# A change to a kernel

A Trainium2 kernel in raw Bass. Each change is traced through the code before it is run; then its result is given, and at the end why.

## The inputs

From the reference program:

~~~python
kernel_name = 'mk_xattn_ffn_d4_seqx_r8_2db85e'
~~~

The reference program's inputs, by name, type and shape:

~~~text
x: float32 [8, 256, 128]
ctx_1024: float32 [8, 512, 128]
fside_1x1xSxS2_0: float32 [1, 1, 256, 512]
mask_Bx1xSxS2_ik1: int32 [8, 1, 256, 512]
mask_BxS2_ik0: int32 [8, 512]
L0_xattn_Wq: float32 [128, 128]
L0_xattn_bq: float32 [128]
L0_xattn_Wk: float32 [128, 128]
L0_xattn_bk: float32 [128]
L0_xattn_Wv: float32 [128, 128]
L0_xattn_bv: float32 [128]
L0_xattn_Wo: float32 [128, 128]
L0_xattn_bo: float32 [128]
L0_ffn_gate_w: float32 [128, 8]
L0_ffn_w1: float32 [8, 128, 512]
L0_ffn_w2: float32 [8, 512, 128]
L1_xattn_Wq: float32 [128, 128]
L1_xattn_Wk: float32 [128, 128]
L1_xattn_Wv: float32 [128, 128]
L1_xattn_Wo: float32 [128, 128]
L1_ffn_ln_w: float32 [128]
L1_ffn_Wg: float32 [128, 8]
L1_ffn_bg: float32 [8]
L1_ffn_W1a: float32 [8, 128, 512]
L1_ffn_b1a: float32 [8, 512]
L1_ffn_W1b: float32 [8, 128, 512]
L1_ffn_b1b: float32 [8, 512]
L1_ffn_W2: float32 [8, 512, 128]
L1_ffn_b2: float32 [8, 128]
L2_xattn_ln_gamma: float32 [128]
L2_xattn_ln_beta: float32 [128]
L2_xattn_w_q: float32 [128, 1024]
L2_xattn_w_kv: float32 [128, 2048]
L2_xattn_w_out: float32 [1024, 128]
L2_xattn_b_out: float32 [128]
L2_xattn_gate: float32 [1]
L2_ffn_gate_w: float32 [128, 8]
L2_ffn_gate_b: float32 [8]
L2_ffn_w1: float32 [8, 128, 512]
L2_ffn_b1: float32 [8, 512]
L2_ffn_w2: float32 [8, 512, 128]
L2_ffn_b2: float32 [8, 128]
L3_xattn_wq: float32 [128, 16, 8]
L3_xattn_wk: float32 [128, 16, 8]
L3_xattn_wv: float32 [128, 16, 8]
L3_xattn_wo: float32 [16, 8, 128]
L3_ffn_W_base: float32 [128, 128]
L3_ffn_b_base: float32 [128]
L3_ffn_W_enc: float32 [8, 128, 32]
L3_ffn_b_enc: float32 [8, 32]
L3_ffn_W_dec: float32 [8, 32, 128]
L3_ffn_b_dec: float32 [8, 128]
L3_ffn_W_down: float32 [8, 128, 64]
L3_ffn_b_down: float32 [8, 64]
L3_ffn_W_up: float32 [8, 64, 128]
L3_ffn_b_up: float32 [8, 128]
L3_ffn_connected_idx: int32 [8]
~~~

## The kernel

This version passes the check below. Parts that the changes do not touch are left out, as marked.

~~~python
from contextlib import ExitStack
import numpy as np
import concourse.bass as bass
from concourse import mybir
F32 = mybir.dt.float32
BF16 = mybir.dt.bfloat16
I32 = mybir.dt.int32
ALU = mybir.AluOpType
ACT = mybir.ActivationFunctionType
AX = mybir.AxisListType
P = 128
B, S, D = 8, 256, 128
S2 = 512
QC, KC = S // P, S2 // P
TILES = B * QC
TOK = B * S
KTOK = B * S2
# ... lines 18 to 20 left out
def wait(eng, sem, value):
    if isinstance(value, int) and value <= 0:
        return
    eng.wait_ge(sem, value)
class Phase:
    def __init__(self, nc, name):
        self.nc, self.name, self.stack, self.sems = nc, name, ExitStack(), []
    def sb(self, name, shape, dt=F32):
        return self.stack.enter_context(self.nc.sbuf_tensor(f"{self.name}_{name}", shape, dt))
# ... lines 30 to 42 left out
        self.eng, self.sem, self.n = eng, sem, 0
# ... lines 44 to 51 left out
HEADS = 16
# ... lines 53 to 60 left out
def setup_phase(nc, core, dram):
    ph = Phase(nc, "setup")
    ctx = ph.sb("ctx", [P, KTOK // P, D])
    x_in, ctx_in, made, cleared, tr, cp, filled, rows_in = (ph.sem(n) for n in (
# ... lines 65 to 135 left out
def looped(eng, count, body):
    body(0)
    with eng.Fori(1, count) as it:
        body(it)
def project_phase(nc, core, dram, layer, held):
    ph = Phase(nc, f"proj{layer}")
# ... lines 142 to 341 left out
            dve.sem_inc(s["normed"], 1)
# ... lines 343 to 375 left out
UNIT = 8
UNITS = B * HEADS // UNIT
RING = 4
GROUP = 4
LAST = UNITS + 3
def core_phase(nc, core, dram, layer, held):
    ph = Phase(nc, f"core{layer}")
# ... lines 383 to 386 left out
    pT = [ph.sb(f"pT{g}", [P, GROUP, KC, S]) for g in range(2)]
# ... lines 388 to 391 left out
    mT = [ph.sb(f"mT{u}", [3 * UNIT, S], BF16) for u in range(2)]
    uT = [ph.sb(f"uT{g}", [P, S]) for g in range(2)]
    rec = ph.sb("rec", [P, QC, HEADS])
# ... lines 395 to 404 left out
    A, Bk, C, Dk, M = core.ps[0:2], core.ps[2:4], core.ps[4], core.ps[5:7], core.ps[7]
    SH, NO = 7, 3
    def steps(eng, step):
        for n in range(RING):
            step(n, n, 0)
        with eng.Fori(1, UNITS // RING) as it:
            for n in range(RING):
                step(it * RING + n, n, it)
        for n in range(UNITS, LAST):
            step(n, n % RING, n // RING)
    def has(n, lag):
        return not isinstance(n, int) or 0 <= n - lag < UNITS
    with nc.Block() as block:
        @block.sync
        def _(sp):
            sp.wait_ge(s["zeroed"], 2 * RING)
            def load(n, r, q):
                hf = r % 2
                b = q * 2 + r // 2
                wait(sp, s["pv"], q * (2 * RING) + (2 * r - 2 * (RING - 1)))
                h = slice(hf * UNIT, hf * UNIT + UNIT)
                sp.dma_start(ks[r][0:USED, :, :], core.kd[:, h, bass.ds(b * S2, S2)]).then_inc(s[f"in{r}"], 16)
                sp.dma_start(qs[r][0:USED, :, :], core.qd[:, h, bass.ds(b * S, S)]).then_inc(s[f"in{r}"], 16)
                sp.dma_start(vs[r][:, :, :, :], core.vd[bass.ds(b, 1), :, :, h, :].rearrange("o p k h d -> (o p) k h d")
                             ).then_inc(s[f"in{r}"], 16)
                if masked and hf == 0:
                    sp.dma_start(mrow[r // 2][:, :, :], core.mrd[bass.ds(b, 1)].rearrange("o p q k -> (o p) q k")
                                 ).then_inc(s[f"mrow_in{r // 2}"], 16)
                if masked and hf == 1:
                    sp.dma_start(mcol[r // 2][:, :, :], core.mcd[bass.ds(b, 1)].rearrange("o p k q -> (o p) k q")
                                 ).then_inc(s[f"mcol_in{r // 2}"], 16)
            def step(n, r, it):
                if not isinstance(n, int) or RING - 1 <= n < UNITS - 1:
                    load(n + 1, (r + 1) % RING, it + 1 if r == RING - 1 else it)
                if has(n, 1):
                    u, r1 = (r - 1) % 2, (r - 1) % RING
                    sp.wait_ge(s["m_cp"], n)
                    for i in range(3):
                        sp.dma_start(qs[r1][SHIFT_ROW + i:SHIFT_ROW + i + 1, :, :], mT[u][i * UNIT:i * UNIT + UNIT, :]
                                     ).then_inc(s[f"shift_in{r1}"], 16)
# ... lines 445 to 459 left out
        def _(pe):
            def step(n, r, it):
                r2, r3 = (r - 2) % RING, (r - 3) % RING
                q2 = it - (1 if r < 2 else 0)
                for j in range(UNIT):
# ... lines 465 to 471 left out
                    if has(n, 2):
# ... lines 473 to 476 left out
                        for hf in range(2):
                            wait(pe, s["exped"], n * 16 + (2 * j + hf - 1 - 32))
                            for k in range(2):
                                kc, o = 2 * hf + k, Bk[hf][:, k * S:k * S + S]
# ... lines 481 to 495 left out
                    if j in (1, 5):
                        lag, g, rr = (3, 1, r3) if j == 1 else (2, 0, r2)
                        if has(n, lag):
# ... lines 499 to 501 left out
                            for k in range(KC):
                                for i in range(GROUP):
                                    ins = pe.matmul(C[32 * i:32 * i + DH + 1, 0:S], vs[rr][:, k, g * GROUP + i, :],
                                                    pT[g][:, i, k, :], start=(k == 0), stop=(k == KC - 1),
                                                    skip_group_check=True)
# ... lines 507 to 518 left out
                    if r % 2 == 0 and has(n, 3):
                        bt = it * 2 + (r - 4) // 2
# ... lines 521 to 534 left out
        def _(act):
            def step(n, r, it):
                for j in range(UNIT):
                    if has(n, 2):
                        g = j // GROUP
                        if j % GROUP == 0:
                            wait(act, s["pv"], n * 2 + (g + 1 - 6))
                        for hf in range(2):
                            act.wait_ge(s["s2"], n * 16 + (2 * j + hf + 1 - 32))
                            act.activation(pT[g][:, j % GROUP, 2 * hf:2 * hf + 2, :],
                                           Bk[hf][:, :].rearrange("p (k q) -> p k q", k=2), ACT.Exp).then_inc(s["exped"], 1)
                    if j == 3 and has(n, 1):
                        u = (r - 1) % 2
                        act.wait_ge(s["m_tr"], n)
                        r3 = (r - 3) % RING
                        wait(act, s[f"shift_in{r3}"], it * 48 + (48 if r == 3 else 0))
                        act.activation(mT[u][:, :], M[0:3 * UNIT, 0:S], ACT.Copy).then_inc(s["m_cp"], 1)
                    if j in (1, 5):
                        lag, g = (3, 1) if j == 1 else (2, 0)
                        if has(n, lag):
                            G = n * 2 + (g - 2 * lag)
                            act.wait_ge(s["pv"], G + 1)
                            wait(act, s["u_tr"], G - 1)
                            act.activation(uT[g][:, :], C[:, 0:S], ACT.Copy).then_inc(s["u_cp"], 1)
                    if j == 5 and r % 2 == 0 and has(n, 3):
                        bt = it * 2 + (r - 4) // 2
                        act.wait_ge(s["a_tr"], bt + 1)
                        act.activation(attT[:, :], M[:, 0:S], ACT.Copy).then_inc(s["a_cp"], 1)
            steps(act, step)
        @block.vector
        def _(dve):
# ... lines 566 to 579 left out
                dve.sem_inc(s["m3_ready"], 1)
            def step(n, r, it):
                for j in range(UNIT):
                    if has(n, 0):
                        u = r % 2
                        if masked and j == 0 and u == 0:
                            dve.wait_ge(s[f"mrow_in{r // 2}"], it * 16 + 16)
                        for q in range(QC):
                            dve.wait_ge(s["s1"], n * 16 + (2 * j + q + 1))
                            if masked or biased:
                                dve.sem_inc(s["seen"], 1)
                            if masked or biased:
                                other = mrow[r // 2][:, q, :] if masked else held.frow[:, q, :]
                                dve.tensor_tensor_reduce(junk[:, q, :], A[q][:, :], other, 1.0, -3.4e38, ALU.add, ALU.max,
                                                         mx[u][:, q, j:j + 1]).then_inc(s["maxed"], 1)
                            else:
                                dve.tensor_reduce(mx[u][:, q, j:j + 1], A[q][:, :], AX.X, ALU.max).then_inc(s["maxed"], 1)
                    if j == 3 and r % 2 == 0 and has(n, 3):
                        bt = it * 2 + (r - 4) // 2
                        dve.wait_ge(s["u_tr"], bt * 4 + 4)
                        wait(dve, s["a_tr"], bt)
                        for q in range(QC):
                            d = Dk[q][:, :].rearrange("p (h c) -> p h c", c=32)
                            dve.reciprocal(rec[:, q, :], d[:, :, DH:DH + 1].rearrange("p h c -> p (h c)")
                                           ).then_inc(s["norm_ch"], 1)
                        dve.wait_ge(s["norm_ch"], bt * 2 + 2)
                        for q in range(QC):
                            d = Dk[q][:, :].rearrange("p (h c) -> p h c", c=32)
                            ins = dve.tensor_tensor(att[:, q, :].rearrange("p (h c) -> p h c", h=HEADS), d[:, :, 0:DH],
                                                    bc_last(rec[:, q, :], DH), ALU.mult)
                        ins.then_inc(s["normed"], 1)
                    if j == 7 and r % 2 == 0 and has(n, 3):
                        bt = it * 2 + (r - 4) // 2
                        dve.wait_ge(s["wo"], bt + 1)
                        xb = core.xs[:, bass.ds(bt * QC, QC), :]
                        dve.tensor_tensor(xb, M[:, 0:S].rearrange("p (q d) -> p q d", q=QC), xb, ALU.add).then_inc(s["added"], 1)
                if has(n, 0):
                    shift(n, r % 2, it)
# ... lines 618 to 620 left out
    held = Core()
    with ExitStack() as ctx:
        held.wo = ctx.enter_context(nc.sbuf_tensor(f"wo{layer}", [P, D], F32))
# ... lines 624 to 628 left out
EXPERTS = 8
# ... lines 630 to 636 left out
def gate_phase(nc, core, dram, layer, held):
    ph = Phase(nc, f"gate{layer}")
# ... lines 639 to 645 left out
    tot, rec = ph.sb("tot", [P, TILES]), ph.sb("rec", [P, TILES])
# ... lines 647 to 658 left out
    with nc.Block() as block:
        @block.sync
        def _(sp):
            sp.dma_start(gw[:, :], dram[g_name]).then_inc(s["w_in"], 16)
            if layer:
                sp.dma_start(gb[:, :], rows(dram[b_name])).then_inc(s["w_in"], 16)
                sp.dma_start(b2[:, :], dram[f"L{layer}_ffn_b2"]).then_inc(s["w_in"], 16)
            if layer == 1:
                sp.dma_start(lnw[:, :], rows(dram["L1_ffn_ln_w"])).then_inc(s["w_in"], 16)
# ... lines 668 to 670 left out
        def _(pool):
            pool.memset(tri[:, :, :], 1.0).then_inc(s["made"], 1)
            pool.wait_ge(s["made"], 1)
            pool.affine_select(out=tri[:, :, :], in_=tri[:, :, :], compare_op=ALU.is_ge, fill=0.0, base=-1,
                               pattern=[[1, EXPERTS], [-1, EXPERTS]], channel_multiplier=0).then_inc(s["made"], 1)
# ... lines 676 to 679 left out
        def _(pe):
# ... lines 681 to 685 left out
            pe.wait_ge(s["normed"], 1)
            for t in range(4):
                wait(pe, s["xT_cp"], t - 1)
                for k in range(4):
                    ins = pe.transpose(core.ps[4 + t % 2][:, k * P:k * P + P], core.xn[:, 4 * t + k, :], core.ident[:, :])
                ins.then_inc(s["xT"], 1)
            pe.wait_ge(s["xT_cp"], 4)
            pe.wait_ge(s["w_in"], 16 * w_count)
# ... lines 694 to 697 left out
            if layer:
                pe.wait_ge(s["weighed"], 1)
                for t in range(4):
                    wait(pe, s["wT_cp"], t - 1)
                    for k in range(4):
                        ins = pe.transpose(core.ps[4 + t % 2][0:EXPERTS, k * P:k * P + P], held.we[:, 4 * t + k, :], core.ident[:, :])
                    ins.then_inc(s["wT"], 1)
                for t in range(4):
                    pe.wait_ge(s["wT_cp"], t + 1)
# ... lines 707 to 712 left out
        def _(act):
# ... lines 714 to 717 left out
            for t in range(4):
                act.wait_ge(s["xT"], t + 1)
                act.activation(core.xnT[:, t * 512:t * 512 + 512], core.ps[4 + t % 2][:, :], ACT.Copy).then_inc(s["xT_cp"], 1)
            act.wait_ge(s["shifted"], 1)
            act.activation(pr[:, :, :], lg[:, :, :], ACT.Exp).then_inc(s["exped"], 1)
            if layer:
                for t in range(4):
                    act.wait_ge(s["wT"], t + 1)
                    act.activation(weT[:, t * 512:t * 512 + 512], core.ps[4 + t % 2][0:EXPERTS, :], ACT.Copy
                                   ).then_inc(s["wT_cp"], 1)
        @block.vector
        def _(dve):
            chain = Chain(dve, s["ch"])
            layer_norm(dve, s["pw_go"], s["pw_done"], chain, core, (xc, sq, st), 0)
            if layer == 1:
                dve.wait_ge(s["w_in"], 16 * w_count)
                chain(dve.tensor_tensor(sq[:, :, :], core.xn[:, :, :], core.xn[:, :, :], ALU.mult))
                chain(dve.tensor_reduce(st[:, 2, :], sq[:, :, :], AX.X, ALU.add))
                dve.tensor_scalar(st[:, 3, :], st[:, 2, :], 1.0 / D, float(np.finfo(np.float32).eps), ALU.mult, ALU.add
                                  ).then_inc(s["pw_go"], 1)
                dve.wait_ge(s["pw_done"], 2)
                chain(dve.tensor_tensor(xc[:, :, :], core.xn[:, :, :], bc_last(st[:, 4, :], D), ALU.mult))
                chain(dve.tensor_tensor(core.xn[:, :, :], xc[:, :, :], over_tiles(lnw[:, :]), ALU.mult))
            dve.sem_inc(s["normed"], 1)
            dve.wait_ge(s["logits"], 1)
            dve.wait_ge(s["w_in"], 16 * w_count)
# ... lines 744 to 749 left out
            if layer:
# ... lines 751 to 754 left out
                dve.wait_ge(s["made"], 2)
# ... lines 756 to 761 left out
            dve.wait_ge(s["exped"], 1)
# ... lines 763 to 769 left out
            if layer:
                for t in range(4):
                    dve.wait_ge(s["b2_mm"], t + 1)
                    xb = core.xs[:, 4 * t:4 * t + 4, :]
# ... lines 774 to 776 left out
def experts_phase(nc, core, dram, layer, held):
    ph = Phase(nc, f"experts{layer}")
# ... lines 779 to 791 left out
    with nc.Block() as block:
        @block.sync
        def _(sp):
            for e in range(EXPERTS):
                for i, n in enumerate(in_names):
                    sp.dma_start(w1[i][:, e, :], dram[n][e]).then_inc(s[f"w_in{e}"], 16)
                sp.dma_start(w2[:, e, :, :], dram[out_name][e].rearrange("(c p) d -> p c d", p=P)).then_inc(s[f"w_in{e}"], 16)
        @block.tensor
        def _(pe):
            def turn(tb):
                for e in range(EXPERTS + 1):
                    if e < EXPERTS:
                        pe.wait_ge(s[f"w_in{e}"], 16 * n_w)
# ... lines 805 to 811 left out
                    if e > 0:
                        i = tb * EXPERTS + (e - 1)
                        wait(pe, s["added"], i * 4 - 4)
# ... lines 815 to 840 left out
        def _(dve):
            def add(tb, e):
                dve.wait_ge(s["down"], tb * (EXPERTS * 4) + (e * 4 + 4))
                wait(dve, s["added"], tb * (EXPERTS * 4) + e * 4)
                for t in range(4):
                    xt = core.xs[:, bass.ds(tb * 4 + t, 1), :].rearrange("p o d -> p (o d)")
                    w = held.we[:, bass.ds(tb * 4 + t, 1), e:e + 1].rearrange("p o e -> p (o e)")
                    dve.scalar_tensor_tensor(out=xt, in0=outs[e % 2][:, t * P:t * P + P], scalar=w, in1=xt,
                                             op0=ALU.mult, op1=ALU.add).then_inc(s["added"], 1)
            def turn(tb):
                for e in range(EXPERTS):
                    if gated:
                        for f in range(FC):
# ... lines 854 to 856 left out
                            dve.scalar_tensor_tensor(out=h[e % 2][:, f, :], in0=banks[(f * UP + 1) % 4][:, :],
                                                     scalar=held.b1[1][:, e * FC + f:e * FC + f + 1],
                                                     in1=act_a[f % 2][:, :], op0=ALU.add, op1=ALU.mult).then_inc(s["h_ready"], 1)
# ... lines 860 to 865 left out
    held = Core()
    with ExitStack() as ctx:
        held.we = ctx.enter_context(nc.sbuf_tensor(f"we{layer}", [P, TILES, EXPERTS], F32))
        held.b1 = [ctx.enter_context(nc.sbuf_tensor(f"b1_{layer}{i}", [P, EXPERTS * FC], F32)) for i in range(2)]
# ... lines 870 to 873 left out
def choose_phase(nc, core, dram, held):
    ph = Phase(nc, "choose0")
# ... lines 876 to 881 left out
    R = B * EXPERTS
# ... lines 883 to 914 left out
def routed_phase(nc, core, dram, held):
    ph = Phase(nc, "routed0")
# ... lines 917 to 927 left out
    with nc.Block() as block:
        @block.sync
        def _(sp):
            for e in range(EXPERTS):
                sp.dma_start(w1[:, e, :], dram["L0_ffn_w1"][e]).then_inc(s[f"w_in{e}"], 16)
                sp.dma_start(w2[:, e, :, :], dram["L0_ffn_w2"][e].rearrange("(c p) d -> p c d", p=P)).then_inc(s[f"w_in{e}"], 16)
        @block.gpsimd
        def _(pool):
            pool.iota(iota_i[:, :], pattern=[[1, CAP]], base=0, channel_multiplier=0).then_inc(s["made"], 1)
        @block.vector
        def _(dve):
            dve.wait_ge(s["made"], 1)
            dve.tensor_copy(iota[:, :], iota_i[:, :]).then_inc(s["made"], 1)
            dve.wait_ge(s["made"], 2)
# ... lines 942 to 957 left out
            for b in range(B):
                dve.wait_ge(s["sum"], b + 1)
                xb = core.xs[:, QC * b:QC * b + QC, :]
                dve.tensor_tensor(xb, core.ps[6 + b % 2][:, 0:S].rearrange("p (q d) -> p q d", q=QC), xb, ALU.add
                                  ).then_inc(s["added"], 1)
        @block.tensor
        def _(pe):
# ... lines 965 to 978 left out
            for p in range(PAIRS):
                for j in range(2):
                    e = 2 * p + j
                    pe.wait_ge(s[f"w_in{e}"], 32)
# ... lines 983 to 999 left out
            for b in range(B):
                wait(pe, s["added"], b - 1)
# ... lines 1002 to 1007 left out
        def _(act):
            for b in range(B):
# ... lines 1010 to 1012 left out
                for q in range(QC):
                    i = b * QC + q
                    act.wait_ge(s["back_tr"], i + 1)
                    act.activation(back[:, b, :, q * P:q * P + P], core.ps[2 + i % 2][:, :].rearrange("p (e t) -> p e t", e=PAIRS),
                                   ACT.Copy).then_inc(s["back_cp"], 1)
# ... lines 1018 to 1025 left out
    held = Core()
    with ExitStack() as ctx:
        held.we = ctx.enter_context(nc.sbuf_tensor("we0", [P, TILES, EXPERTS], F32))
        held.slot = ctx.enter_context(nc.sbuf_tensor("slot0", [P, QC, B * EXPERTS], F32))
        held.b1 = []
# ... lines 1031 to 1035 left out
def adapters_phase(nc, core, dram):
    ph = Phase(nc, "adapt3")
# ... lines 1038 to 1052 left out
    before = ph.sb("before", [P, B, AD])
    same = ph.sb("same", [P, AD, AD])
# ... lines 1055 to 1061 left out
    with nc.Block() as block:
        @block.sync
        def _(sp):
            def load(dst, src, sem="w_in"):
                sp.dma_start(dst, src).then_inc(s[sem], 16)
# ... lines 1067 to 1078 left out
        def _(pool):
            pool.iota(iota_i[:, :], pattern=[[1, AD]], base=0, channel_multiplier=0).then_inc(s["made"], 1)
            pool.memset(tri[:, :, :], 1.0).then_inc(s["made"], 1)
            pool.memset(ad[:, :, :], 1.0).then_inc(s["made"], 1)
            pool.wait_ge(s["made"], 3)
            pool.affine_select(out=tri[:, :, :], in_=tri[:, :, :], compare_op=ALU.is_ge, fill=0.0, base=-1,
                               pattern=[[1, AD], [-1, AD]], channel_multiplier=0).then_inc(s["made"], 1)
            power(pool, core, st, s["pw_go"], s["pw_done"], 0)
        @block.tensor
        def _(pe):
            pe.wait_ge(s["vec_in"], 48)
            pe.transpose(core.ps[7][:, 0:NV], vec_rows[:, :], core.ident[0:NV, 0:NV]).then_inc(s["vecT"], 1)
            pe.wait_ge(s["normed"], 1)
            for t in range(4):
                wait(pe, s["xT_cp"], t - 1)
                for k in range(4):
                    ins = pe.transpose(core.ps[4 + t % 2][:, k * P:k * P + P], core.xn[:, 4 * t + k, :], core.ident[:, :])
                ins.then_inc(s["xT"], 1)
            pe.wait_ge(s["xT_cp"], 4)
            pe.wait_ge(s["w_in"], 16 * 8)
# ... lines 1099 to 1111 left out
            pe.matmul(core.ps[6][:, 0:B * AD], core.ones[:, :], part[:, :, :], start=True, stop=True).then_inc(s["loss_mm"], 1)
# ... lines 1113 to 1124 left out
            for b in range(B):
                wait(pe, s["added"], b - 1)
                for q in range(QC):
                    o, t = core.ps[2 + b % 2][:, q * P:q * P + P], slice((b * QC + q) * P, (b * QC + q + 1) * P)
                    pe.matmul(o, core.xnT[:, t], wbase[:, :], start=True, stop=False)
# ... lines 1130 to 1134 left out
        def _(act):
            act.wait_ge(s["vecT"], 1)
            act.activation(vec[:, :], core.ps[7][:, 0:NV], ACT.Copy).then_inc(s["vec_cp"], 1)
            for t in range(4):
                act.wait_ge(s["xT"], t + 1)
                act.activation(core.xnT[:, t * 512:t * 512 + 512], core.ps[4 + t % 2][:, :], ACT.Copy).then_inc(s["xT_cp"], 1)
# ... lines 1141 to 1154 left out
            for k in range(2):
                act.activation(adT[:, 4 * k:4 * k + 4, :], core.ps[4 + k][0:AD + 1, :].rearrange("p (b t) -> p b t", b=4), ACT.Copy
                               ).then_inc(s["adT_cp"], 1)
            act.wait_ge(s["masks"], 2)
            for tb in range(TB):
                for c in range(4):
                    act.wait_ge(s["down"], tb * 4 + c + 1)
                    for k in range(2):
                        b = 2 * tb + k
                        act.activation(mid[c][:, b * S:b * S + S], core.ps[c % 2][:, k * S:k * S + S], ACT.Relu,
                                       bias=mbias[:, c, b:b + 1], scale=mask[:, c, b:b + 1]).then_inc(s["mid"], 1)
        @block.vector
        def _(dve):
            chain = Chain(dve, s["ch"])
            layer_norm(dve, s["pw_go"], s["pw_done"], chain, core, (xc, sq, st), 0)
            dve.sem_inc(s["normed"], 1)
            dve.wait_ge(s["xT_cp"], 4)
            dve.wait_ge(s["vec_cp"], 1)
            for tb in range(TB):
                for n in range(AD):
# ... lines 1175 to 1177 left out
                    dve.scalar_tensor_tensor(out=diff[n % 2][:, :], in0=core.ps[2 + n % 2][:, :], scalar=vec[:, 2 + n:3 + n],
                                             in1=core.xnT[:, tb * 512:tb * 512 + 512], op0=ALU.add, op1=ALU.subtract
                                             ).then_inc(s["diff"], 1)
            dve.wait_ge(s["w_in"], 16 * 8)
            dve.wait_ge(s["made"], 4)
            chain(dve.tensor_copy(cidx[:, :], cidx_i[:, :]))
            chain(dve.tensor_copy(iota[:, :], iota_i[:, :]))
            chain(dve.tensor_tensor(same[:, :, :], bc_last(iota[:, :], AD), over_tiles(cidx[:, :], AD), ALU.is_equal))
            dve.wait_ge(s["loss_mm"], 1)
            chain(dve.tensor_copy(loss[:, :, :], core.ps[6][:, 0:B * AD].rearrange("p (b n) -> p b n", b=B)))
            chain(dve.tensor_reduce(least[:, :], loss[:, :, :], AX.X, ALU.min))
            chain(dve.tensor_tensor(loss[:, :, :], loss[:, :, :], bc_last(least[:, :], AD), ALU.is_equal))
            four = [P, B, AD, AD]
            chain(dve.tensor_tensor(cube[:, :, :, :], loss[:, :, :].rearrange("p b (o n) -> p b o n", o=1).to_broadcast(four),
                                    tri[:, :, :].rearrange("p (b n) m -> p b n m", b=1).to_broadcast(four), ALU.mult))
            chain(dve.tensor_reduce(before[:, :, :], cube[:, :, :, :], AX.X, ALU.add))
            chain(dve.tensor_scalar(before[:, :, :], before[:, :, :], 0.0, None, ALU.is_equal))
            chain(dve.tensor_tensor(loss[:, :, :], loss[:, :, :], before[:, :, :], ALU.mult))
            chain(dve.tensor_tensor(cube[:, :, :, :], loss[:, :, :].rearrange("p b (o n) -> p b o n", o=1).to_broadcast(four),
                                    same[:, :, :].rearrange("p (b m) n -> p b m n", b=1).to_broadcast(four), ALU.mult))
            chain(dve.tensor_reduce(ad[:, :, 0:AD].rearrange("p b m -> p b m"), cube[:, :, :, :], AX.X, ALU.add))
            dve.sem_inc(s["chosen"], 1)
            for half in range(2):
                p = slice(64 * half, 64 * half + 64)
                chain(dve.tensor_copy(mask[p, :, :], ad[p, :, 0:AD].rearrange("p b (c m) -> p m c b", m=2)[:, half, :, :]))
            dve.sem_inc(s["masks"], 1)
            dve.tensor_tensor(mbias[:, :, :], mask[:, :, :], bc_last(vec[:, 2 + AD:NV], B), ALU.mult).then_inc(s["masks"], 1)
            for b in range(B):
                dve.wait_ge(s["out"], b + 1)
                xb = core.xs[:, QC * b:QC * b + QC, :]
                dve.tensor_tensor(xb, core.ps[2 + b % 2][:, 0:S].rearrange("p (q d) -> p q d", q=QC), xb, ALU.add
                                  ).then_inc(s["added"], 1)
    ph.close()
DW = 64
INNER = HEADS * DW
HP = HEADS // 2
def wide_norm_phase(nc, core, dram, held):
    ph = Phase(nc, "wnorm")
# ... lines 1216 to 1240 stand in the diff
                for k in range(4):
                    ins = pe.transpose(core.ps[4 + t % 2][:, k * P:k * P + P], core.xn[:, 4 * t + k, :], core.ident[:, :])
# ... lines 1243 to 1248 stand in the diff
                act.wait_ge(s["xT"], t + 1)
                act.activation(core.xnT[:, t * 512:t * 512 + 512], core.ps[4 + t % 2][:, :], ACT.Copy).then_inc(s["xT_cp"], 1)
        @block.vector
        def _(dve):
            chain = Chain(dve, s["ch"])
            layer_norm(dve, s["pw_go"], s["pw_done"], chain, core, (xc, sq, st), 0)
            layer_norm(dve, s["pw_go"], s["pw_done"], chain, core, (xc, sq, st), 1)
            dve.wait_ge(s["w_in"], 64)
            chain(dve.tensor_tensor(xc[:, :, :], core.xn[:, :, :], over_tiles(gamma[:, :]), ALU.mult))
            chain(dve.tensor_tensor(core.xn[:, :, :], xc[:, :, :], over_tiles(beta[:, :]), ALU.add))
            dve.sem_inc(s["normed"], 1)
            dve.wait_ge(s["tanh"], 1)
            chain(dve.tensor_scalar(bo[:, :], bo[:, :], held.tanh[:, 0:1], None, ALU.mult))
            chain(dve.tensor_tensor(core.xs[:, :, :], core.xs[:, :, :], over_tiles(bo[:, :]), ALU.add))
# ... lines 1263 to 1276 stand in the diff
    m3 = ph.sb("m3", [P, QC, 2, 3])
    mT = [ph.sb(f"mT{r}", [P, S], BF16) for r in range(R2)]
# ... lines 1279 to 1311 stand in the diff
            pool.affine_select(out=pick[:, :, :], in_=pick[:, :, :], compare_op=ALU.is_ge, fill=0.0, base=0,
                               pattern=[[-3, 2], [0, P]], channel_multiplier=1).then_inc(s["picked"], 1)
# ... lines 1314 to 1347 stand in the diff
                    pe.wait_ge(s["exped"], n * 4 - 8)
                    pe.wait_ge(s["v_cp"], n - 2)
                    wait(pe, s["normed"], n - 3)
# ... lines 1351 to 1373 stand in the diff
                        pe.wait_ge(s["m3_ready"], n)
                        wait(pe, s["q_cp"], n + 1 if has(n, 0) else N)
# ... lines 1376 to 1405 stand in the diff
                                           Bk[half][:, :].rearrange("p (c q) -> p c q", c=2), ACT.Exp).then_inc(s["exped"], 1)
                    if h == 0 and has(n, 1):
                        act.wait_ge(s["m_tr"], n)
                        wait(act, s["s2"], n * 4 - 8)
                        act.activation(mT[(k - 1) % R2][0:6, :], J[1][0:6, 0:S], ACT.Copy).then_inc(s["m_cp"], 1)
# ... lines 1411 to 1425 stand in the diff
                if has(n, 1):
                    for h in range(2):
# ... lines 1428 to 1437 stand in the diff
                    wait(dve, s["m_tr"], n - 1)
                    def link(ins, i):
                        ins.then_inc(s["shift_ch"], 1)
                        dve.wait_ge(s["shift_ch"], n * SH + (i - SH))
                    link(dve.tensor_scalar(mneg[:, :, :], m, -1.0, None, ALU.mult), 1)
                    link(dve.tensor_copy(mp[0][:, :, :], mneg[:, :, :]), 2)
                    link(dve.tensor_copy(m3[:, :, :, 0], mp[0][:, :, :]), 3)
                    link(dve.tensor_tensor(mrest[:, :, :], mneg[:, :, :], mp[0][:, :, :], ALU.subtract), 4)
                    link(dve.tensor_copy(mp[1][:, :, :], mrest[:, :, :]), 5)
# ... lines 1447 to 1469 stand in the diff
        wide_norm_phase(nc, core, dram, held)
        wide_core_phase(nc, core, dram, held)
SUBLAYERS = ("attn0", "ffn0", "attn1", "ffn1", "attn2", "ffn2", "attn3", "ffn3")
def build(nc, dram, out, phases=SUBLAYERS):
    core = Core()
    with ExitStack() as ctx:
        def sb(name, shape, dt=F32):
            return ctx.enter_context(nc.sbuf_tensor(name, shape, dt))
        core.xs, core.xn = sb("xs", [P, TILES, D]), sb("xn", [P, TILES, D])
        core.ctxT, core.xnT = sb("ctxT", [P, KTOK]), sb("xnT", [P, TOK])
        core.ident, core.identb = sb("ident", [P, P]), sb("identb", [P, P], BF16)
        core.half = sb("half", [P, TILES])
        core.ones = sb("ones", [P, P])
        core.ps = [ctx.enter_context(nc.psum_tensor(f"ps{i}", [P, 512], F32)) for i in range(8)]
        core.kd = nc.dram_tensor("k_rows", [USED, HEADS, KTOK], BF16, kind="Internal").ap()
        core.qd = nc.dram_tensor("q_rows", [USED, HEADS, TOK], BF16, kind="Internal").ap()
        core.vd = nc.dram_tensor("v_rows", [B, P, KC, HEADS, DH + 1], F32, kind="Internal").ap()
        core.mrd = nc.dram_tensor("mask_rows", [B, P, QC, S2], BF16, kind="Internal").ap()
        core.mcd = nc.dram_tensor("mask_cols", [B, P, KC, S], BF16, kind="Internal").ap()
        setup_phase(nc, core, dram)
        for ph in phases:
            if ph == "attn2":
                wide_attention(nc, core, dram)
            elif ph.startswith("attn"):
                attention(nc, core, dram, int(ph[4:]))
            elif ph in ("ffn1", "ffn2"):
                top2_ffn(nc, core, dram, int(ph[3:]))
            elif ph == "ffn0":
                routed_ffn(nc, core, dram)
            elif ph == "ffn3":
                adapters_phase(nc, core, dram)
        done = ctx.enter_context(nc.semaphore("stored"))
        with nc.Block() as block:
            @block.sync
            def _(sp):
                sp.dma_start(out.rearrange("b (q p) d -> p (b q) d", p=P), core.xs[:, :, :]).then_inc(done, 16)
# ... lines 1506 to 1512 left out
    arrays, dram = {}, {}
# ... lines 1514 to 1516 left out
        dram[name] = nc.dram_tensor(f"in_{name}", a.shape, _mybir.dt.from_np(a.dtype), kind="ExternalInput").ap()
# ... lines 1518 to 1521 left out
~~~

## The check

Each version is built for the chip and then run in the instruction-level simulator with its race detector on. The run must end, and the outputs must be finite and agree with the reference within bounds. A version can fail by a data race, a semaphore race, a deadlock, NaN or inf, wrong values, a read of memory that it has not written, or a refusal by the build. The simulator fills memory that was never written with NaN and refuses most reads of bytes that still belong to an earlier tile. The race detector takes semaphore waits and drains, with what follows from them, as order. Queue order serves between TensorE's matmuls and transposes, except in the row-tile case below; on another engine it does not order a compute instruction's write after an earlier compute instruction's read, whatever the distance. It also counts as data races, when nothing orders them, two engines on one PSUM bank and 32-partition quadrant, reads included; two matmuls from different row tiles of one tiling mode into one bank and quadrant; and two Pool instructions in which different Q7 cores both read or both write the same 16 partitions, the cores being counted from each operand's start partition. A wait on an engine's compute instruction covers its earlier compute instructions. Most reads of SBUF or PSUM bytes last written under another tensor's name are refused, padding included.

## Change 1, to the kernel above

~~~diff
--- before.py
+++ after.py
@@ -1216,25 +1216,42 @@
     xc, sq, st = ph.sb("xc", [P, TILES, D]), ph.sb("sq", [P, TILES, D]), ph.sb("st", [P, 5, TILES])
     gamma, beta, bo = ph.sb("gamma", [P, D]), ph.sb("beta", [P, D]), ph.sb("bo", [P, D])
     gate = ph.sb("gate", [P, 1])
-    names = ["w_in", "big_in", "ch", "pw_go", "pw_done", "normed", "xT", "xT_cp", "tanh"]
+    wq = ph.sb("wq", [P, INNER])
+    wT = ph.sb("wT", [P, 2, HP, P])
+    names = ["w_in", "big_in", "out_in", "ch", "pw_go", "pw_done", "normed", "xT", "xT_cp", "tanh", "wT_mm", "wT_cp", "wm_mm", "wm_cp"]
     s = {n: ph.sem(n) for n in names}
     with nc.Block() as block:
         @block.sync
         def _(sp):
+            sp.dma_start(wq[:, :], dram["L2_xattn_w_q"]).then_inc(s["big_in"], 16)
+            sp.dma_start(held.wkv[:, :], dram["L2_xattn_w_kv"]).then_inc(s["big_in"], 16)
             sp.dma_start(gamma[:, :], rows(dram["L2_xattn_ln_gamma"])).then_inc(s["w_in"], 16)
             sp.dma_start(beta[:, :], rows(dram["L2_xattn_ln_beta"])).then_inc(s["w_in"], 16)
             sp.dma_start(bo[:, :], rows(dram["L2_xattn_b_out"])).then_inc(s["w_in"], 16)
             sp.dma_start(gate[:, :], rows(dram["L2_xattn_gate"])).then_inc(s["w_in"], 16)
-            sp.dma_start(held.wq[:, :], dram["L2_xattn_w_q"]).then_inc(s["big_in"], 16)
-            sp.dma_start(held.wkv[:, :], dram["L2_xattn_w_kv"]).then_inc(s["big_in"], 16)
-            sp.dma_start(held.wout[:, :, :], dram["L2_xattn_w_out"].rearrange("(c p) d -> p c d", p=P)).then_inc(s["big_in"], 16)
-            sp.wait_ge(s["big_in"], 48)
+            sp.dma_start(held.wout[:, :, :], dram["L2_xattn_w_out"].rearrange("(c p) d -> p c d", p=P)).then_inc(s["out_in"], 16)
+            sp.wait_ge(s["out_in"], 16)
         @block.gpsimd
         def _(pool):
             power(pool, core, st, s["pw_go"], s["pw_done"], 0)
             power(pool, core, st, s["pw_go"], s["pw_done"], 1)
         @block.tensor
         def _(pe):
+            pe.wait_ge(s["big_in"], 32)
+            for t in range(2 * HP // 4):
+                wait(pe, s["wT_cp"], t - 1)
+                for k in range(4):
+                    w, p = divmod(4 * t + k, HP)
+                    ins = pe.transpose(core.ps[t % 2][:, k * P:k * P + P], (wq, held.wkv)[w][:, p * P:p * P + P], core.ident[:, :])
+                ins.then_inc(s["wT_mm"], 1)
+            pe.wait_ge(s["wT_cp"], 2 * HP // 4)
+            for t in range(2 * HP // 4):
+                wait(pe, s["wm_cp"], t - 1)
+                for k in range(4):
+                    p, h = divmod(4 * t + k, 2)
+                    d = slice(DW * h, DW * h + DW)
+                    ins = pe.matmul(core.ps[2 + t % 2][:, k * P:k * P + P], wT[d, 0, p, :], wT[d, 1, p, :], start=True, stop=True)
+                ins.then_inc(s["wm_mm"], 1)
             pe.wait_ge(s["normed"], 1)
             for t in range(4):
                 wait(pe, s["xT_cp"], t - 1)
@@ -1243,6 +1260,15 @@
                 ins.then_inc(s["xT"], 1)
         @block.scalar
         def _(act):
+            act.activation(held.ctx16[:, :], core.ctxT[:, :], ACT.Copy)
+            for t in range(2 * HP // 4):
+                act.wait_ge(s["wT_mm"], t + 1)
+                act.activation(wT[:, :, :, :].rearrange("p w n d -> p (w n d)")[:, t * 512:t * 512 + 512], core.ps[t % 2][:, :],
+                               ACT.Copy).then_inc(s["wT_cp"], 1)
+            for t in range(2 * HP // 4):
+                act.wait_ge(s["wm_mm"], t + 1)
+                act.activation(held.wm[:, 4 * t:4 * t + 4, :], core.ps[2 + t % 2][:, :].rearrange("p (h d) -> p h d", h=4),
+                               ACT.Copy, scale=DW ** -0.5).then_inc(s["wm_cp"], 1)
             act.wait_ge(s["w_in"], 64)
             act.activation(held.tanh[:, :], gate[:, :], ACT.Tanh).then_inc(s["tanh"], 1)
             for t in range(4):
@@ -1263,14 +1289,14 @@
     ph.close()
 def wide_core_phase(nc, core, dram, held):
     ph = Phase(nc, "wide")
-    R, R2 = 4, 2
-    ctxb = ph.sb("ctxb", [P, S2])
-    k32 = [ph.sb(f"k32_{r}", [P, S2]) for r in range(R)]
-    k16 = [ph.sb(f"k16_{r}", [P, S2], BF16) for r in range(R2)]
+    R, R2, TURN = 4, 2, 2 * HP
+    ctxb = [ph.sb(f"ctxb{u}", [P, S2]) for u in range(2)]
     q32 = [ph.sb(f"q32_{r}", [P, 2, S]) for r in range(R)]
     q16 = [ph.sb(f"q16_{r}", [P, 2, S], BF16) for r in range(R2)]
     v = [ph.sb(f"v{r}", [P, KC, P]) for r in range(R)]
     pT = [ph.sb(f"pT{r}", [P, 2, KC, S]) for r in range(R2)]
+    half_sum = ph.sb("half_sum", [P, 2, KC // 2, S])
+    key_sum = [ph.sb(f"key_sum{r}", [P, 2, S]) for r in range(R2)]
     mx = [ph.sb(f"mx{r}", [P, QC, 2]) for r in range(R2)]
     mneg, mrest = ph.sb("mneg", [P, QC, 2]), ph.sb("mrest", [P, QC, 2])
     mp = [ph.sb(f"mp{i}", [P, QC, 2], BF16) for i in range(2)]
@@ -1279,33 +1305,36 @@
     pick = ph.sb("pick", [P, 2, P], BF16)
     rec = ph.sb("rec", [P, S])
     un = [ph.sb(f"un{r}", [P, S]) for r in range(R2)]
-    names = ["made", "picked", "ctx_in", "k_mm", "k_cp", "q_mm", "q_cp", "q16_cp", "v_mm", "v_cp", "s1", "maxed", "shift_ch",
-             "m3_ready", "m_tr", "m_cp", "s2", "exped", "pv", "rec", "normed", "o_mm", "added"]
+    names = ["made", "picked", "ctx_in0", "ctx_in1", "q_mm", "q_cp", "q16_cp", "v_mm", "v_cp", "s1", "maxed", "shift_ch",
+             "m3_ready", "m_tr", "m_cp", "s2", "exped", "halved", "summed", "pv", "sum_mm", "rec", "normed", "o_mm", "added"]
     s = {n: ph.sem(n) for n in names}
     A, Bk, J, C, O = core.ps[0:2], core.ps[2:4], core.ps[4:6], core.ps[6], core.ps[7]
     N = B * HP
     SH = 7
-    SCALE = DW ** -0.5
     def steps(eng, step):
-        for k in range(HP):
+        for k in range(TURN):
             step(k, k, 0)
-        with eng.Fori(1, B) as it:
-            for k in range(HP):
-                step(it * HP + k, k, it)
-        for k in range(3):
-            step(N + k, k, B)
+        with eng.Fori(1, N // TURN) as it:
+            for k in range(TURN):
+                step(it * TURN + k, k, it)
+        for k in range(4):
+            step(N + k, k, N // TURN)
     def has(n, lag):
         return not isinstance(n, int) or 0 <= n - lag < N
     with nc.Block() as block:
         @block.sync
         def _(sp):
-            def load(b):
-                wait(sp, s["v_mm"], b * HP)
-                sp.dma_start(ctxb[:, :], core.ctxT[:, bass.ds(b * S2, S2)]).then_inc(s["ctx_in"], 16)
-            looped(sp, B, load)
+            def load(it):
+                for u in range(2):
+                    wait(sp, s["s2"], it * (TURN * 4) + (u * HP - HP) * 4)
+                    sp.dma_start(ctxb[u][:, :], core.ctxT[:, bass.ds(it * (2 * S2) + u * S2, S2)]).then_inc(s[f"ctx_in{u}"], 16)
+            for u in range(2):
+                sp.dma_start(ctxb[u][:, :], core.ctxT[:, u * S2:u * S2 + S2]).then_inc(s[f"ctx_in{u}"], 16)
+            with sp.Fori(1, B // 2) as it:
+                load(it)
         @block.gpsimd
         def _(pool):
-            for t in q32 + mT:
+            for t in mT:
                 pool.memset(t[:], 0.0).then_inc(s["made"], 1)
             pool.memset(pick[:, :, :], 1.0).then_inc(s["picked"], 1)
             pool.wait_ge(s["picked"], 1)
@@ -1314,34 +1343,45 @@
             pool.wait_ge(s["picked"], 2)
             pool.affine_select(out=pick[:, :, :], in_=pick[:, :, :], compare_op=ALU.is_gt, fill=0.0, base=3,
                                pattern=[[3, 2], [0, P]], channel_multiplier=-1).then_inc(s["picked"], 1)
+            def step(n, k, it):
+                if has(n, 3):
+                    p = pT[(k - 3) % R2]
+                    pool.wait_ge(s["exped"], n * 4 - 8)
+                    pool.tensor_tensor(half_sum[:, :, :, :], p[:, :, 0:KC // 2, :], p[:, :, KC // 2:KC, :], ALU.add
+                                       ).then_inc(s["halved"], 1)
+                    pool.wait_ge(s["halved"], n - 2)
+                    wait(pool, s["sum_mm"], n - 4)
+                    pool.tensor_tensor(key_sum[(k - 3) % R2][:, :, :], half_sum[:, :, 0, :], half_sum[:, :, 1, :], ALU.add
+                                       ).then_inc(s["summed"], 1)
+            steps(pool, step)
         @block.tensor
         def _(pe):
-            pe.wait_ge(s["made"], R + R2)
+            pe.wait_ge(s["made"], R2)
             pe.wait_ge(s["picked"], 3)
             def step(n, k, it):
-                pair, r, r2 = k, k % R, k % R2
+                pair, bu = k % HP, k // HP
                 if has(n, 0):
-                    wait(pe, s["v_cp"], n)
-                    pe.matmul(J[0][:, :], held.wkv[:, pair * P:pair * P + P], core.ctxT[:, bass.ds(it * S2, S2)],
-                              start=True, stop=True).then_inc(s["k_mm"], 1)
                     wait(pe, s["m_cp"], n - 1)
-                    pe.matmul(J[1][:, 0:S], held.wq[:, pair * P:pair * P + P], core.xnT[:, bass.ds(it * S, S)],
-                              start=True, stop=True).then_inc(s["q_mm"], 1)
+                    wait(pe, s["q16_cp"], n)
+                    for h in range(2):
+                        ins = pe.matmul(J[1][:, h * S:h * S + S], held.wm[:, 2 * pair + h, :],
+                                        core.xnT[:, bass.ds(it * (2 * S) + bu * S, S)], start=True, stop=True)
+                    ins.then_inc(s["q_mm"], 1)
                 if has(n, 1):
-                    m = n - 1
-                    pe.wait_ge(s["k_cp"], n)
                     pe.wait_ge(s["q16_cp"], n)
+                    kb = (k - 1) // HP
                     for h in range(2):
                         for q in range(QC):
                             wait(pe, s["maxed"], n * 4 + (2 * h + q - 1 - 4))
-                            pe.matmul(A[q][:, :], q16[(k - 1) % R2][:, h, q * P:q * P + P], k16[(k - 1) % R2][:, :],
+                            pe.matmul(A[q][:, :], q16[(k - 1) % R2][:, h, q * P:q * P + P],
+                                      held.ctx16[:, bass.ds(it * (2 * S2) + kb * S2, S2)],
                                       start=True, stop=True).then_inc(s["s1"], 1)
                 if has(n, 0):
-                    pe.wait_ge(s["k_cp"], n + 1)
-                    if k == 0:
-                        pe.wait_ge(s["ctx_in"], it * 16 + 16)
+                    wait(pe, s["v_cp"], n)
+                    if pair == 0:
+                        pe.wait_ge(s[f"ctx_in{bu}"], it * 16 + 16)
                     for c in range(KC):
-                        ins = pe.matmul(J[0][:, c * P:c * P + P], ctxb[:, c * P:c * P + P],
+                        ins = pe.matmul(J[0][:, c * P:c * P + P], ctxb[bu][:, c * P:c * P + P],
                                         held.wkv[:, INNER + pair * P:INNER + pair * P + P], start=True, stop=True)
                     ins.then_inc(s["v_mm"], 1)
                 if has(n, 3):
@@ -1351,23 +1391,19 @@
                     r3 = (k - 3) % R
                     for c in range(KC):
                         for h in range(2):
-                            pe.matmul(C[64 * h:64 * h + DW, 0:S], v[r3][:, c, h * DW:h * DW + DW], pT[r3 % R2][:, h, c, :],
-                                      start=(c == 0), stop=(c == KC - 1), skip_group_check=True)
-                    for c in range(KC):
-                        for h in range(2):
-                            ins = pe.matmul(C[64 * h:64 * h + DW, S:2 * S], core.ones[:, 0:DW], pT[r3 % R2][:, h, c, :],
+                            ins = pe.matmul(C[64 * h:64 * h + DW, 0:S], v[r3][:, c, h * DW:h * DW + DW], pT[r3 % R2][:, h, c, :],
                                             start=(c == 0), stop=(c == KC - 1), skip_group_check=True)
                     ins.then_inc(s["pv"], 1)
                 for h in range(2):
                     if has(n, 2):
                         if h == 0:
                             pe.wait_ge(s["m_cp"], n - 1)
-                        r3 = (k - 2) % R
+                        r3, cb = (k - 2) % R, (k - 2) // HP % 2
                         for half in range(2):
                             wait(pe, s["exped"], n * 4 + (2 * h + half - 1 - 8))
                             for c in range(2):
                                 kc, o = 2 * half + c, Bk[half][:, c * S:c * S + S]
-                                pe.matmul(o, k32[r3][:, kc * P:kc * P + P], q32[r3][:, h, :], start=True, stop=False)
+                                pe.matmul(o, ctxb[cb][:, kc * P:kc * P + P], q32[r3][:, h, :], start=True, stop=False)
                                 ins = pe.matmul(o, pick[:, h, :], mT[r3 % R2][:, :], start=False, stop=True)
                             ins.then_inc(s["s2"], 1)
                     if h == 0 and has(n, 1):
@@ -1376,30 +1412,36 @@
                         for q in range(QC):
                             ins = pe.transpose(J[1][0:6, q * P:q * P + P], m3[:, q, :, :], core.ident[:, :])
                         ins.then_inc(s["m_tr"], 1)
-                if has(n, 3):
-                    p3 = (k - 3) % HP
-                    pe.wait_ge(s["normed"], n - 2)
-                    if p3 == 0:
-                        wait(pe, s["added"], it)
+                    if h == 0 and has(n, 3):
+                        pe.wait_ge(s["summed"], n - 2)
+                        for hh in range(2):
+                            ins = pe.matmul(C[64 * hh:64 * hh + DW, S:2 * S], core.ones[:, 0:DW], key_sum[(k - 3) % R2][:, hh, :],
+                                            start=True, stop=True, skip_group_check=True)
+                        ins.then_inc(s["sum_mm"], 1)
+                if has(n, 4):
+                    p4 = (k - 4) % HP
+                    pe.wait_ge(s["normed"], n - 3)
+                    if p4 == 0:
+                        wait(pe, s["added"], it * 2 + (k - 4) // HP)
                     for q in range(QC):
-                        ins = pe.matmul(O[:, q * P:q * P + P], un[(k - 3) % R2][:, q * P:q * P + P], held.wout[:, p3, :],
-                                        start=(p3 == 0 and q == 0), stop=(p3 == HP - 1), skip_group_check=True)
+                        ins = pe.matmul(O[:, q * P:q * P + P], un[(k - 4) % R2][:, q * P:q * P + P], held.wout[:, p4, :],
+                                        start=(p4 == 0 and q == 0), stop=(p4 == HP - 1), skip_group_check=True)
                     ins.then_inc(s["o_mm"], 1)
             steps(pe, step)
         @block.scalar
         def _(act):
-            act.wait_ge(s["made"], R + R2)
+            act.wait_ge(s["made"], R2)
             def step(n, k, it):
                 if has(n, 0):
-                    act.wait_ge(s["k_mm"], n + 1)
+                    act.wait_ge(s["q_mm"], n + 1)
                     wait(act, s["s2"], n * 4 - 12)
-                    act.activation(k32[k % R][:, :], J[0][:, :], ACT.Copy)
-                    wait(act, s["s1"], n * 4 - 4)
-                    act.activation(k16[k % R2][:, :], J[0][:, :], ACT.Copy).then_inc(s["k_cp"], 1)
+                    act.activation(q32[k % R][:, :, :], J[1][:, :].rearrange("p (h q) -> p h q", h=2), ACT.Copy
+                                   ).then_inc(s["q_cp"], 1)
                 for h in range(2):
                     if has(n, 2):
                         if h == 0:
                             wait(act, s["pv"], n - 3)
+                            wait(act, s["halved"], n - 3)
                         for half in range(2):
                             act.wait_ge(s["s2"], n * 4 + (2 * h + half + 1 - 8))
                             act.activation(pT[k % R2][:, h, 2 * half:2 * half + 2, :],
@@ -1411,15 +1453,8 @@
             steps(act, step)
         @block.vector
         def _(dve):
-            dve.wait_ge(s["made"], R + R2)
             def step(n, k, it):
                 if has(n, 0):
-                    dve.wait_ge(s["q_mm"], n + 1)
-                    wait(dve, s["s2"], n * 4 - 12)
-                    for h in range(2):
-                        p = slice(64 * h, 64 * h + 64)
-                        ins = dve.tensor_scalar(q32[k % R][p, h, :], J[1][p, 0:S], SCALE, None, ALU.mult)
-                    ins.then_inc(s["q_cp"], 1)
                     wait(dve, s["s1"], n * 4 - 4)
                     dve.wait_ge(s["q_cp"], n + 1)
                     dve.tensor_copy(q16[k % R2][:, :, :], q32[k % R][:, :, :]).then_inc(s["q16_cp"], 1)
@@ -1428,10 +1463,6 @@
                         for q in range(QC):
                             dve.wait_ge(s["s1"], n * 4 + (2 * h + q + 1 - 4))
                             dve.tensor_reduce(mx[(k - 1) % R2][:, q, h:h + 1], A[q][:, :], AX.X, ALU.max).then_inc(s["maxed"], 1)
-                if has(n, 0):
-                    dve.wait_ge(s["v_mm"], n + 1)
-                    wait(dve, s["pv"], n - 3)
-                    dve.tensor_copy(v[k % R][:, :, :], J[0][:, :].rearrange("p (c d) -> p c d", c=KC)).then_inc(s["v_cp"], 1)
                 if has(n, 1):
                     m = mx[(k - 1) % R2][:, :, :]
                     dve.wait_ge(s["maxed"], n * 4)
@@ -1447,23 +1478,29 @@
                     link(dve.tensor_copy(m3[:, :, :, 1], mp[1][:, :, :]), 6)
                     link(dve.tensor_tensor(m3[:, :, :, 2], mrest[:, :, :], mp[1][:, :, :], ALU.subtract), 7)
                     dve.sem_inc(s["m3_ready"], 1)
+                if has(n, 0):
+                    dve.wait_ge(s["v_mm"], n + 1)
+                    wait(dve, s["pv"], n - 3)
+                    dve.tensor_copy(v[k % R][:, :, :], J[0][:, :].rearrange("p (c d) -> p c d", c=KC)).then_inc(s["v_cp"], 1)
                 if has(n, 3):
-                    dve.wait_ge(s["pv"], n - 2)
+                    dve.wait_ge(s["sum_mm"], n - 2)
                     dve.reciprocal(rec[:, :], C[:, S:2 * S]).then_inc(s["rec"], 1)
                     dve.wait_ge(s["rec"], n - 2)
                     wait(dve, s["o_mm"], n - 4)
                     dve.tensor_tensor(un[(k - 3) % R2][:, :], C[:, 0:S], rec[:, :], ALU.mult).then_inc(s["normed"], 1)
-                    if (k - 3) % HP == HP - 1:
-                        dve.wait_ge(s["o_mm"], it * HP)
-                        xb = core.xs[:, bass.ds(it * QC - QC, QC), :]
-                        dve.scalar_tensor_tensor(out=xb, in0=O[:, 0:S].rearrange("p (q d) -> p q d", q=QC),
-                                                 scalar=held.tanh[:, 0:1], in1=xb, op0=ALU.mult, op1=ALU.add).then_inc(s["added"], 1)
+                if has(n, 4) and (k - 4) % HP == HP - 1:
+                    dve.wait_ge(s["o_mm"], n - 3)
+                    bt = it * (2 * QC) + (k - 4) // HP * QC
+                    xb = core.xs[:, bass.ds(bt, QC), :]
+                    dve.scalar_tensor_tensor(out=xb, in0=O[:, 0:S].rearrange("p (q d) -> p q d", q=QC),
+                                             scalar=held.tanh[:, 0:1], in1=xb, op0=ALU.mult, op1=ALU.add).then_inc(s["added"], 1)
             steps(dve, step)
     ph.close()
 def wide_attention(nc, core, dram):
     held = Core()
     with ExitStack() as ctx:
-        held.wq = ctx.enter_context(nc.sbuf_tensor("wq2", [P, INNER], F32))
+        held.wm = ctx.enter_context(nc.sbuf_tensor("wm2", [P, 2 * HP, P], F32))
+        held.ctx16 = ctx.enter_context(nc.sbuf_tensor("ctx16", [P, KTOK], BF16))
         held.wkv = ctx.enter_context(nc.sbuf_tensor("wkv2", [P, 2 * INNER], F32))
         held.wout = ctx.enter_context(nc.sbuf_tensor("wout2", [P, HP, D], F32))
         held.tanh = ctx.enter_context(nc.sbuf_tensor("tanh2", [P, 1], F32))
~~~

### Trace

**Step 1. The diff by hunks.**
- wnorm set-up: adds `wq` [P, 1024] and `wT` [P, 2, 8, 128], and semaphores `out_in`, `wT_mm`, `wT_cp`, `wm_mm`, `wm_cp`. `big_in` now covers two DMAs.
- wnorm PE: 16 transposes into ps[0..1], then 16 matmuls into ps[2..3], all before the `xn` transposes.
- wnorm ACT: writes `held.ctx16`, evacuates `wT`, and writes `held.wm` scaled.
- wide buffers: `k32` and `k16` go, `ctxb` is doubled, `half_sum` and `key_sum` are new, and TURN = 16.
- wide SP: ctxb reloads wait on `s2`.
- wide Pool: new per-pair steps that add over the key chunks.
- wide PE: q goes through `wm` into J[1], scores use `ctx16` and `ctxb`, J[0] serves v only, the sum matmul is separate, and the output lags by 4.
- wide ACT: writes `q32` from J[1]. wide DVE: the v copy moves, and the output add lags by 4.
- `wide_attention`: `wm` and `ctx16` replace `held.wq`.

**Step 2. Transposes.** For t = 0..3 and k = 0..3, `divmod(4 * t + k, HP)` gives w = 0 for t = 0, 1 and w = 1 for t = 2, 3. The output is ps[t % 2], columns k*128. PE first has `pe.wait_ge(s["big_in"], 32)`, which covers both weight DMAs. At t = 2 it waits `wT_cp` >= 1, so ACT has read ps[0] before it is rewritten. The flat view of `wT` puts block 4t+k at (w*8+p)*128, so the index agrees. `pe.wait_ge(s["wT_cp"], 4)` stands before any read of `wT`.

**Step 3. The matmuls that form wm.** The lines are `d = slice(DW * h, DW * h + DW)` and `pe.matmul(core.ps[2 + t % 2][:, k * P:k * P + P], wT[d, 0, p, :], wT[d, 1, p, :], start=True, stop=True)`.
For t = 0: k = 0 has p = 0, h = 0, operands on partitions 0-63, output ps[2] columns 0-127. k = 1 has p = 0, h = 1, operands on partitions 64-127, output ps[2] columns 128-255. k = 2 is back on 0-63, and k = 3 on 64-127.
Each contraction is 64 rows and each output spans all 128 partitions, hence all four quadrants of one bank.
Question: are these one row tile? The Trainium skill (TensorE: Matmul & The Clock Gate) says that the row of the tile position follows the operands' start partition. Partition 0 and partition 64 with 64 rows are therefore two row tiles of one tiling mode.
Does anything order k = 0 and k = 1? The only wait in the loop is `wait(pe, s["wm_cp"], t - 1)` before k = 0, and the only increment follows k = 3. Nothing stands between them.
Queue order does not serve under the check across row tiles of one tiling mode that write one bank and quadrant. The Trainium skill's PSUM page says that different row tiles may not access one bank at the same time, that software must keep them apart, and that disjoint columns still collide. This is a PSUM conflict, and it occurs in all four trips (ps[2], ps[3], ps[2], ps[3]).

**Step 4. Could the build stop earlier?** New operands: fp32 stationary and moving slices at starts 0 and 64, which are legal tile rows. `ctx16` is bf16 with bf16 `q16`. Pool's `tensor_tensor` works on SBUF only. ACT reads PSUM, or SBUF for `ctx16`, and writes SBUF. Space: held grows by 8 + 8 - 4 = 12 KiB, and the wide phase by 2 - 8 - 2 + 4 + 4 = 0. The wide phase total is near 120 KiB, far from the limit. No refusal shows.

**Step 5. Values of wm.** The output is out[dx, dc] = sum over d of Wq[dx, d]·Wk[dc, d]. The later matmul gives `wm`.T @ xnT, on context channels, which is then contracted with `ctxb`. The scale DW^-0.5 is applied in ACT. The product is right.

**Step 6. ctxb reloads.** At it = 1, u = 0 waits `s2` >= 32 (pairs 0-7 done) and u = 1 waits 64 (pairs 0-15). PE's read index `(k - 2) // HP % 2` at k = 0, 1 gives 1, the older batch. Consumers wait `ctx_in0` 32 at k = 0 and `ctx_in1` 32 at k = 8. Each semaphore's next DMA follows an `s2` count that itself follows PE's wait on the previous one.

**Step 7. Pool's half_sum.** At step n+1 Pool overwrites `half_sum`, which its own `key_sum` add read at step n. Is that write after read ordered, since queue order does not do it? The wait is `exped` >= 4n - 4, whose last increments come from h = 1 of pair n-2. That `s2` is issued after PE's `pe.wait_ge(s["summed"], n - 2)`, placed after h = 0. So the chain summed → s2 → exped orders it. `key_sum` reuse waits `sum_mm` n-4, which covers pair n-5. `pT` reuse waits both `pv` and `halved` at n-3.

**Step 8. Banks in the wide phase.** J[1] is written for q after `m_cp` n-1 and `q16_cp` n, and the last ACT read precedes both. `m_tr` waits `q_cp` n+1. J[0] is now used by v alone, under `v_cp` n. In C, the sum matmul's start clears bits only after the pv group has finished, and pv waits `normed` n-3. pv and the sum use all 128 rows with column tiles in different quadrants, so no row tiles differ there.

**Step 9. Lag 4 and the tail.** In DVE, k = 11, n = 11 adds batch 0 with bt = 0. At n = 19 (it = 1, k = 3), bt = 4 - 2 = 2. At n = 67 (it = 4, k = 3), bt = 14. The wait `o_mm` n-3 equals pairs 0..n-4. PE at k = 4 waits `added` 2·it, and at k = 12 waits 2·it + 1. `un` reuse waits `o_mm` n-4. The counts agree, and no cyclic wait appears: DVE produces m3 before its v copy, and PE's v matmul at step n needs only `v_cp` n from the step before.

**Step 10. Weighing.** The wide phase closes. The fault met first is in wnorm: neighbouring matmuls from row tiles 0 and 64 write one bank in all quadrants with no wait between them. It does not depend on a trip or a schedule, and the race detector counts it by its stated rule. Results in the simulator would probably be numerically right, and the report should be a data race on ps[2]. The remaining doubt is whether the builder places a 64-row operand as a row tile at all, which the operands' start partitions indicate.

Verdict before the run: it fails with a data race (chance of passing: 8 in 100).

### Result

The version failed with a data race.

~~~text
PsumBankConflict: PSUM bank conflict (core 0): PE WRITE(ps2) and the earlier PE WRITE(ps2) both use PSUM bank 2, partitions 0-31, and nothing orders them: the earlier instruction is PE instruction #4867 and engine PE is only synchronized with PE instructions through #4866. PSUM collision: two Tensor Engine matmuls from different row tiles (stationary operands at SBUF partitions 0 and 64, tiling mode 64x128) write the same PSUM bank quadrant (partitions 0-127 and 0-127) without ordering. The PE array runs different row tiles of one tiling mode concurrently; on trn2 this is NRT error 1004 (PSUM_COLLISION) at 4 or more fp32 columns per matmul and silently wrong sums at 1-2 columns.
Prior Instruction I-10730 :  PE Matmult wait:S[wnorm_wT_cp]>=4 out=[dt.float32@ps2_set:[[512, 128], [1, 128]]] in=[dt.float32@wnorm_wT_set+1024:[[2048, 64], [1, 128]], dt.float32@wnorm_wT_set:[[2048, 64], [1, 128]]] start_tensor_calc=True stop_tensor_calc=True tile_size=(64, 128) tile_position=(0, 0) 
Current Instruction I-10731 :  PE Matmult out=[dt.float32@ps2_set+128:[[512, 128], [1, 128]]] in=[dt.float32@wnorm_wT_set+132096:[[2048, 64], [1, 128]], dt.float32@wnorm_wT_set+131072:[[2048, 64], [1, 128]]] start_tensor_calc=True stop_tensor_calc=True tile_size=(64, 128) tile_position=(64, 0) 
~~~

## Trying a fix

Step 3 found this. I-10730 (row position 0) and I-10731 (row position 64) are its k = 0 and k = 1 at t = 0, both into ps2 after `wT_cp` >= 4. The repair must give each row tile its own bank; making `h` equal `t % 2` does so.

~~~diff
--- before.py
+++ after.py
@@ -1249,5 +1249,5 @@
                 wait(pe, s["wm_cp"], t - 1)
                 for k in range(4):
-                    p, h = divmod(4 * t + k, 2)
+                    p, h = t // 2 * 4 + k, t % 2
                     d = slice(DW * h, DW * h + DW)
                     ins = pe.matmul(core.ps[2 + t % 2][:, k * P:k * P + P], wT[d, 0, p, :], wT[d, 1, p, :], start=True, stop=True)
@@ -1268,5 +1268,7 @@
             for t in range(2 * HP // 4):
                 act.wait_ge(s["wm_mm"], t + 1)
-                act.activation(held.wm[:, 4 * t:4 * t + 4, :], core.ps[2 + t % 2][:, :].rearrange("p (h d) -> p h d", h=4),
+                g = t // 2 * 4
+                act.activation(held.wm[:, :, :].rearrange("p (n h) d -> p n h d", h=2)[:, g:g + 4, t % 2, :],
+                               core.ps[2 + t % 2][:, :].rearrange("p (n d) -> p n d", n=4),
                                ACT.Copy, scale=DW ** -0.5).then_inc(s["wm_cp"], 1)
             act.wait_ge(s["w_in"], 64)
~~~

Even trips now use row tile 0 and ps[2] alone, odd trips row tile 64 and ps[3] alone, so no bank sees both tiles. Bank reuse two trips later still waits on `wm_cp`. ACT scatters each trip to `wm` indices 2 * p + h, which the wide phase reads. Counts and space stay the same. The main risk is a second fault in the rewritten wide phase, hidden so far; its recounted waits show none. Chance of passing: 85 in 100.

The patched version passed the check.

The run confirms that the patched version passes, rewritten wide phase included; it was not run on a chip. The patch cures the fault: each bank now takes one row tile, with no added wait or semaphore, and the change stays whole. It gives up alternating row tiles inside a trip, so two tiles can meet only where trips meet. The try's "must give each row tile its own bank" is too strict: a semaphore wait on the earlier matmul before each change of row tile inside a trip would also order the writes.

## Why change 1 failed

The rule that decides the case is the Trainium skill's, from its PSUM page: different row tiles must not access one bank at the same time, and software must order them.

Before the change there was no product for `held.wm`. The q and k matmuls took 128-partition slices of `held.wq`, `held.wkv`, `core.xnT` and `core.ctxT`, so no second row tile arose there.

A chip would be harmed: the skill reports measured error 1004 at 4 or more columns, and these matmuls write 128.

The trace in hindsight. The forecast before the first run was right. The result settles step 10's doubt about placement, since the message prints 64-row tiles at rows 0 and 64. The pass of the patched version bears out the wide phase that steps 6 to 9 traced.

Step 8's "the last ACT read precedes both" is false: that read is the copy that increments `m_cp`. `q16_cp` n comes earlier, ahead of the `m3_ready` that the transposes wait for; from n = 2 on, `m_cp` alone protects J[1] there; at n = 1, where no such copy has run and the `m_cp` wait is skipped, `q16_cp` orders the `q32` copy's read.

Step 9's "needs only `v_cp` n" is false: at `pair == 0` the v matmul also waits `ctx_in{bu}`. Neither slip changes its conclusion.

Step 10's guess that the failing version would give right values in the simulator was not run.

To carry over. When a change adds TensorE matmuls whose operands start at different partitions with fewer than 128 rows, check that any two of them from different row tiles of one tiling mode write different PSUM banks or different 32-partition quadrants, or are ordered by a semaphore wait or a drain; disjoint columns of one bank and quadrant do not suffice.
